# A change to a kernel

A Trainium2 kernel in raw Bass. Each change is traced through the code before it is run; then its result is given, and at the end why.

## The inputs

The reference program's inputs, by name, type and shape:

~~~text
L0_attn_x: float32 [2, 1024, 128]
L0_attn_w_qkv: float32 [128, 3072]
L0_attn_w_out: float32 [1024, 128]
L0_attn_b_out: float32 [128]
L0_attn_logit_scale: float32 [16, 1, 1]
L0_ffn_Wr: float32 [128, 8]
L0_ffn_W1: float32 [8, 128, 512]
L0_ffn_b1: float32 [8, 512]
L0_ffn_W2: float32 [8, 512, 128]
L0_ffn_b2: float32 [8, 128]
L0_c: float32 [2, 128]
L0_wmod: float32 [128, 768]
L1_attn_w_qkv: float32 [128, 3072]
L1_attn_w_o: float32 [1024, 128]
L1_attn_log_p: float32 [16, 1, 1]
L1_attn_log_a: float32 [16, 1, 1]
L1_attn_w1: float32 [32, 32]
L1_attn_b1: float32 [32]
L1_attn_w2: float32 [32, 16]
L1_attn_b2: float32 [16]
L1_ffn_router_weight: float32 [32, 128]
L1_ffn_e_score_correction_bias: float32 [32]
L1_ffn_gate_up_proj: float32 [32, 128, 128]
L1_ffn_down_proj: float32 [32, 128, 64]
L1_ffn_shared_gate: float32 [256, 128]
L1_ffn_shared_up: float32 [256, 128]
L1_ffn_shared_down: float32 [128, 256]
L1_c: float32 [2, 128]
L1_wmod: float32 [128, 768]
~~~

## The kernel

This version passes the check below. Parts that the changes do not touch are left out, as marked.

~~~python
from contextlib import ExitStack
import concourse.bass as bass
import numpy as np
from concourse import mybir
F32 = mybir.dt.float32
F16 = mybir.dt.float16
U32 = mybir.dt.uint32
ALU = mybir.AluOpType
ACT = mybir.ActivationFunctionType
AX = mybir.AxisListType
P = 128
B = 2
N = 1024
D = 128
H = 16
DH = 64
NT = N // P
# ... lines 18 to 26 left out
class Core:
# ... lines 28 to 35 left out
    def signals(self, names):
        out = []
        for n in names.split():
            if n not in self.named:
                self.named[n] = self.ctx.enter_context(self.nc.semaphore(n))
            out.append(self.named[n])
        return out
# ... lines 43 to 50 left out
def modulation(core, X, ident, tri, ones, expo, mod, gate, rows):
    nc, ins = core.nc, core.ins
    cond_in, rest_in, ones_made, condT_ready, modulated, act_step, dve_step = core.signals(
# ... lines 54 to 135 left out
def layer_norm(core, X, xT, ident, expo, shift, scale, bias_row=None, loads=None):
    nc = core.nc
    summed, averaged, centered, squared, sq_summed, powered, normed, biased, xhatT, evac = core.signals(
# ... lines 139 to 199 left out
def project_qkv(core, layer, b, xT, w_qkv, qT, kT, V, ident, extra, q_dram=None,
                load=None, weights=None, q_stored=None, qs=None):
    nc = core.nc
    (x_copied, q_made, k_made, v_made, v_out, squared_q, squared_k, dve_step, inverted, rooted, product,
     q_ready, k_ready, qT_made, kT_made, qT_out, kT_out, q_copied) = core.signals(
        "x_copied q_made k_made v_made v_out squared_q squared_k dve_step inverted rooted product "
        "q_ready k_ready qT_made kT_made qT_out kT_out q_copied")
    core.clear_signals()
    with ExitStack() as c:
# ... lines 209 to 229 left out
        if layer == 1:
            @block.gpsimd
            def _(pool):
                pool.sem_inc(q_ready, 1)
                pool.sem_inc(k_ready, 1)
# ... lines 235 to 279 left out
        def _(act):
# ... lines 281 to 284 left out
            def root(t, j):
                act.wait_ge(inverted, 2 * t + j + 1)
# ... lines 287 to 318 left out
            act.sem_inc(v_out, 2)
            act.sem_inc(kT_out, 2)
# ... lines 321 to 326 left out
        def _(dve):
            def normalize(t, j, first):
# ... lines 329 to 334 left out
                if j == 0:
                    nc.vector.reciprocal(rn[j][:, :], rn[j][:, :]).then_inc(dve_step, 1)
                    dve.wait_ge(dve_step, 5 * t + 3)
                    nc.vector.tensor_tensor(rn[j][:, :], rn[j][:, :], extra[:, :], op=ALU.mult).then_inc(inverted, 1)
                else:
                    nc.vector.reciprocal(rn[j][:, :], rn[j][:, :]).then_inc(inverted, 1)
# ... lines 341 to 362 left out
            def tile(t, first, last):
                step = normalize if layer == 0 else rotate
                step(t, 0, first)
# ... lines 366 to 368 left out
                step(t, 1, first)
            copy_x(0)
            if layer == 0:
                dve.sem_inc(q_ready, 1)
                dve.sem_inc(k_ready, 1)
# ... lines 374 to 377 left out
            if layer == 1:
                i = TILES[0]
# ... lines 380 to 385 left out
def cosine_attention(core, b, X, qT, kT, V, w_out, ones, room, gate, loads=None):
    nc = core.nc
    (s_made, exp_made, acc_step, sum_made, inv_made, pv_made, oT_out, y_made, y_scaled, x_done) = core.signals(
        "s_made exp_made acc_step sum_made inv_made pv_made oT_out y_made y_scaled x_done")
    core.clear_signals()
    RING, KB = 5, N // P
    groups = [(half, a) for half in range(N // BANK) for a in range(NP)]
    steps = [(g, kb) for g in range(len(groups)) for kb in range(KB)]
    Y_AT = 14
    with ExitStack() as c:
# ... lines 396 to 400 left out
        S = [core.psum(c, "ca_s", 2 * BANK) for _ in range(2)]
# ... lines 402 to 405 left out
        def added(n):
            g, kb = steps[n]
# ... lines 408 to 413 left out
        def _(pe):
            def scores(n):
                g, kb = steps[n]
# ... lines 417 to 424 left out
            def values(n):
                g, kb = steps[n]
                half, a = groups[g]
                pe.wait_ge(exp_made, n + 1)
                if kb == 0 and g >= 2:
                    pe.wait_ge(oT_out, g - 1)
# ... lines 431 to 433 left out
                last.then_inc(pv_made, 1)
# ... lines 435 to 442 left out
            def project(half):
                pe.wait_ge(oT_out, NP * (half + 1))
# ... lines 445 to 451 left out
                last.then_inc(y_made, 1)
            for n in range(0, len(steps) + 2, 2):
                if n < len(steps):
# ... lines 455 to 461 left out
                if n == len(steps) // 2 + Y_AT:
# ... lines 463 to 466 left out
        def _(act):
            for n, (g, kb) in enumerate(steps):
                act.wait_ge(s_made, n + 1)
                if n >= RING:
                    act.wait_ge(pv_made, n - RING + 1)
# ... lines 472 to 475 left out
        def _(dve):
            def accumulate(n):
                g, kb = steps[n]
# ... lines 479 to 485 left out
            def invert(g, part):
                at = slice(part * BANK // 2, (part + 1) * BANK // 2)
                if part == 0:
                    dve.wait_ge(sum_made, g + 1)
                    if g:
                        dve.wait_ge(oT_out, g)
                nc.vector.reciprocal(inv[:, at], sums[:, at]).then_inc(inv_made, 1)
            def normalize(g):
                half, a = groups[g]
                dve.wait_ge(inv_made, 2 * g + 2)
                dve.wait_ge(pv_made, KB * g + KB)
                nc.vector.tensor_tensor(oT[:, a, half * BANK:(half + 1) * BANK], O[g % 2][:, :], inv[:, :], op=ALU.mult).then_inc(oT_out, 1)
            def residual(half):
                dve.wait_ge(y_made, half + 1)
                if half:
                    dve.wait_ge(x_done, half)
# ... lines 502 to 505 left out
                nc.vector.tensor_tensor(rows, rows, yg[:, :, :], op=ALU.add).then_inc(x_done, 1)
            for n, (g, kb) in enumerate(steps):
# ... lines 508 to 513 left out
                if n == len(steps) // 2 + Y_AT + 7:
# ... lines 515 to 526 left out
        at = 0
# ... lines 528 to 578 left out
def first_experts(core, X, xT, ident, tri, ones, gate_fm, m0, slot_x, slot_y, router_in, experts_in, slots_zeroed, kerple, raw, second, second_dram, raw_in, second_stored):
    nc, ins = core.nc, core.ins
    kerple_in, par, b1k, b2k, w1k, kron1, kron2, hid_tab, score_tab = kerple
    (banked, banked_out, kerple_act, kerple_dve, tab_made, multiplied, logits_made, act_step, dve_step, pick_made, counts_made, spread_made, back_made, rows_made, gate_rows_made, b1_in,
     index_made, scattered0, scattered1, xs_in0, xs_in1, xs_in2, xs_in3, turned, turned_out, h_made, g_made,
     y_made, y_copied, y_stored0, y_stored1, y0_in, y1_in0, y1_in1, y1_in2, y1_in3, mixed) = core.signals(
        "banked banked_out kerple_act kerple_dve tab_made multiplied logits_made act_step dve_step pick_made counts_made spread_made back_made rows_made gate_rows_made b1_in "
        "index_made scattered0 scattered1 xs_in0 xs_in1 xs_in2 xs_in3 turned turned_out h_made g_made "
        "y_made y_copied y_stored0 y_stored1 y0_in y1_in0 y1_in1 y1_in2 y1_in3 mixed")
# ... lines 588 to 593 left out
    with ExitStack() as c:
# ... lines 595 to 629 left out
        def _(sp):
# ... lines 631 to 633 left out
            for k in range(TOP0):
# ... lines 635 to 639 left out
                if k == 0:
                    sp.wait_ge(banked_out, sum(copies))
# ... lines 642 to 663 left out
        def _(pe):
# ... lines 665 to 690 left out
            for n, (src, _) in enumerate(batches):
                if n >= 2:
                    pe.wait_ge(banked_out, sum(copies[:n - 1]))
# ... lines 694 to 698 left out
            for to, lo, hi in table:
                last = nc.tensor.matmul(to[:, 0:hi - lo], w1k[0:64, :], hid_tab[0:64, lo:hi], start=True, stop=True)
            last.then_inc(multiplied, 1)
            def turn(i):
                k, j = divmod(i, NB)
                pe.wait_ge(xs_in[2 * k + (4 * j + 3) // (NC // 2)], 16)
                if i < 2:
                    pe.wait_ge(banked_out, sum(copies))
# ... lines 707 to 720 left out
            def down(n, part):
# ... lines 722 to 729 left out
                if part == 2:
                    last.then_inc(y_made, 1)
# ... lines 732 to 745 left out
        def _(act):
# ... lines 747 to 764 left out
            for u in range(NU * FC):
                n, f = divmod(u, FC)
                act.wait_ge(h_made, u + 1)
                if n >= 2:
                    act.wait_ge(y_made, n - 1)
                nc.scalar.activation(G[u % GRING][:, :], Hp[u % 2][:, 0:CAP0], ACT.Gelu, bias=m0.b1[:, n % E0, f:f + 1]).then_inc(g_made, 1)
        @block.vector
        def _(dve):
# ... lines 773 to 792 left out
            def choose(k):
# ... lines 794 to 798 left out
                nc.vector.sem_inc(pick_made, 1)
            def place_rows(k):
# ... lines 801 to 814 left out
                nc.vector.sem_inc(index_made, 1)
# ... lines 816 to 831 left out
            nc.vector.sem_inc(index_made, 1)
# ... lines 833 to 838 left out
            for of, lo, hi in table:
                nc.vector.tensor_scalar(hid_tab[:, lo:hi], of[:, 0:hi - lo], b1k[:, 0:1], None, op0=ALU.add).then_inc(kerple_dve, 1)
            dve.wait_ge(experts_in, 48)
            made = 0
            for n in range(NU + 1):
# ... lines 844 to 848 left out
                if n >= 1:
                    x = (n - 1) % E0
                    base = m0.b2[:, x * D:(x + 1) * D]
                    dve.wait_ge(y_made, n)
                    nc.vector.tensor_tensor(ys[n - 1][:, :, :], Yp[(n - 1) % 2][:, 0:3 * D].rearrange("p (c d) -> p c d", d=D),
                                            base.unsqueeze(1).to_broadcast([P, 3, D]), op=ALU.add).then_inc(y_copied, 1)
# ... lines 855 to 866 left out
def add_transposed(nc, dve, X, Y, yT, back, gate_fm, y_out, yT_made, x_done):
# ... lines 868 to 871 left out
    for j in range(T // BANK):
        dve.wait_ge(yT_made, j + 1)
        rows = X[:, 4 * j:4 * j + 4, :]
        nc.vector.tensor_tensor(rows, rows, back[j][:, :].rearrange("p (t d) -> p t d", d=D), op=ALU.add).then_inc(x_done, 1)
# ... lines 876 to 883 left out
def second_experts(core, X, xT, wts_dram, ident, tri, ones, gate_fm, router, loaded, second, second_in):
    nc = core.nc
    guT, dnT, rwT, sgT, suT, sdT = second.guT, second.dnT, second.rwT, second.sgT, second.suT, second.sdT
    (logits_made, act_step, dve_step, pick_made, counts_made, w_made, wT_made, wT_out, stored,
     sg_made, su_made, s_silu, s_copied, s_prod, s_down,
     wb_in0, wb_in1, g_made, u_made, g_cut, u_cut, u_scaled, silu_made, prod_made, down_made, y_out, yT_made, x_done) = core.signals(
        "logits_made act_step dve_step pick_made counts_made w_made wT_made wT_out stored "
        "sg_made su_made s_silu s_copied s_prod s_down "
        "wb_in0 wb_in1 g_made u_made g_cut u_cut u_scaled silu_made prod_made down_made y_out yT_made x_done")
# ... lines 893 to 897 left out
    with ExitStack() as c:
# ... lines 899 to 1030 left out
        def _(dve):
# ... lines 1032 to 1039 left out
            then(nc.vector.tensor_tensor(v[:, :, :], score[:, :, :], router.bias[:, :].unsqueeze(1).to_broadcast([P, TT, E1]), op=ALU.add))
            for t in range(TT):
                nc.vector.max(top[:, t, :], v[:, t, :]).then_inc(dve_step, 1)
            done += TT
            dve.wait_ge(dve_step, done)
            eighth = top[:, :, TOP1 - 1:TOP1].to_broadcast([P, TT, E1])
            then(nc.vector.tensor_tensor(gt[:, :, :], v[:, :, :], eighth, op=ALU.is_gt))
            then(nc.vector.tensor_tensor(eq[:, :, :], v[:, :, :], eighth, op=ALU.is_equal))
            then(nc.vector.tensor_reduce(room[:, :], gt[:, :, :], axis=AX.X, op=ALU.add))
            then(nc.vector.tensor_scalar(room[:, :], room[:, :], -1.0, float(TOP1), op0=ALU.mult, op1=ALU.add))
            then(nc.vector.tensor_tensor_scan(flat(rk), router.reset_e[:, :], flat(eq), 0.0, op0=ALU.mult, op1=ALU.add))
            then(nc.vector.tensor_tensor(rk[:, :, :], rk[:, :, :], wide(room), op=ALU.is_le))
            then(nc.vector.tensor_tensor(eq[:, :, :], eq[:, :, :], rk[:, :, :], op=ALU.mult))
            then(nc.vector.tensor_tensor(byt(OH), eq[:, :, :], gt[:, :, :], op=ALU.add))
            nc.vector.sem_inc(pick_made, 1)
            then(nc.vector.tensor_tensor(w[:, :, :], score[:, :, :], byt(OH), op=ALU.mult))
            then(nc.vector.tensor_reduce(s[:, :], w[:, :, :], axis=AX.X, op=ALU.add))
            then(nc.vector.tensor_scalar(s[:, :], s[:, :], 1e-20, None, op0=ALU.add))
            then(nc.vector.reciprocal(r[:, :], s[:, :]))
            then(nc.vector.tensor_tensor(w[:, :, :], w[:, :, :], wide(r), op=ALU.mult))
            dve.wait_ge(counts_made, 1)
            then(nc.vector.tensor_copy(flat(TO), pst[:, :]))
            then(nc.vector.tensor_tensor_scan(flat(RK), router.reset_t[:, :], flat(TO), 0.0, op0=ALU.mult, op1=ALU.add))
            then(nc.vector.tensor_tensor(flat(RK), flat(RK), flat(TO), op=ALU.subtract))
            then(nc.vector.tensor_tensor(flat(RK), flat(RK), psc[:, :], op=ALU.add))
            then(nc.vector.tensor_scalar(flat(RK), flat(RK), float(CAP1), 2.5, op0=ALU.is_le, op1=ALU.mult))
            then(nc.vector.tensor_tensor(w[:, :, :], w[:, :, :], byt(RK), op=ALU.mult))
            nc.vector.sem_inc(w_made, 1)
            dve.wait_ge(s_prod, SHARED)
            for n, (m, j) in enumerate(units):
                dve.wait_ge(g_made, n + 1)
                if n >= R:
                    dve.wait_ge(silu_made, n - R + 1)
                nc.vector.tensor_scalar(g[n % R][:, :], Gp[n % R][:, :], LIMIT, None, op0=ALU.min).then_inc(g_cut, 1)
                dve.wait_ge(u_made, n + 1)
                if n >= R:
                    dve.wait_ge(prod_made, n - R + 1)
                nc.vector.tensor_scalar(u[n % R][:, :], Up[n % R][:, :], LIMIT, -LIMIT, op0=ALU.min, op1=ALU.max).then_inc(u_cut, 1)
                dve.wait_ge(u_cut, n + 1)
                dve.wait_ge(wb_in[m % 2], 32 * (m // 2 + 1))
                nc.vector.tensor_tensor(u[n % R][:, :], u[n % R][:, :], WB[m % 2][:, j * BANK:(j + 1) * BANK],
                                        op=ALU.mult).then_inc(u_scaled, 1)
                dve.wait_ge(u_scaled, n + 1)
                dve.wait_ge(silu_made, n + 1)
                if n >= R:
                    dve.wait_ge(down_made, n - R + 1)
                else:
                    dve.wait_ge(s_down, SHARED)
                nc.vector.tensor_tensor(h[n % R][:, :], u[n % R][:, :], a[n % R][:, :], op=ALU.mult).then_inc(prod_made, 1)
            dve.wait_ge(down_made, len(units))
            add_transposed(nc, dve, X, Y, yT, Gp + Up, gate_fm, y_out, yT_made, x_done)
NG = 16
QA, QQ = 2, 4
ORIGIN = N
TABLE = ORIGIN + P
HID = 2 * H
QR = P // NG
TILES = [i for m in range(NT // 2) for i in (NT // 2 - 1 - m, NT // 2 + m)]
ROW = N + P
def load_kerple(core, sp, loaded, par, b1, b2, w1k, kron1, kron2, hid_tab, score_tab):
    nc, ins = core.nc, core.ins
    w1, w2 = ins["L1_attn_w1"], ins["L1_attn_w2"]
    with nc.allow_non_contiguous_dma(reason="a few small weights"):
        for q in range(QQ):
            cols = slice(HID * q, HID * (q + 1))
            for a in range(QA):
                lo = 64 * a + H * q
                sp.dma_start(kron1[lo:lo + H, cols], w1[0:H, :]).then_inc(loaded, 16)
            sp.dma_start(w1k[H * q:H * (q + 1), cols], w1[H:2 * H, :]).then_inc(loaded, 16)
            sp.dma_start(kron2[cols, H * q:H * (q + 1)], w2).then_inc(loaded, 16)
            sp.dma_start(b1[cols, :], ins["L1_attn_b1"].rearrange("(m a) -> m a", a=1)).then_inc(loaded, 16)
        for r in range(P // H):
            rows = slice(H * r, H * (r + 1))
            sp.dma_start(par[rows, 0:1], ins["L1_attn_log_p"].rearrange("h a c -> h (a c)")).then_inc(loaded, 16)
            sp.dma_start(par[rows, 1:2], ins["L1_attn_log_a"].rearrange("h a c -> h (a c)")).then_inc(loaded, 16)
            sp.dma_start(b2[rows, 0:1], ins["L1_attn_b2"].rearrange("(h a) -> h a", a=1)).then_inc(loaded, 16)
    sp.dma_start(hid_tab[:, :], ins["const_dist"]).then_inc(loaded, 16)
    sp.dma_start(score_tab[:, :], ins["const_mask"]).then_inc(loaded, 16)
def refined_attention(core, b, X, arena, kT, V, w_out, ident, gate, qs, q_stored, q_dram, kron1, kron2, hid_tab, score_tab, spare):
    nc = core.nc
    SLOTS, LAG = 6, 4
    f_in = core.signals("f_in0 f_in1")
    (q_in, q_spread, s_made, hp_read, h_made, gelu_made, r_made, padded, kerple_added, f_made, max_step,
     max_made, p_made, inverted, p_normed, z_made, z_out, pv_made, oT_out, y_made, x_step, x_done) = core.signals(
        "q_in q_spread s_made hp_read h_made gelu_made r_made padded kerple_added f_made max_step "
        "max_made p_made inverted p_normed z_made z_out pv_made oT_out y_made x_step x_done")
    core.clear_signals()
    length = [(i + 1) * P for i in TILES]
    base = [0 if k % 2 == 0 else ROW - length[k] for k in range(NT)]
    HG = NG // 2
    chunks = [[(at, min(BANK, length[k] - at), min(4, BANK // min(BANK, length[k] - at))) for at in range(0, length[k], BANK)]
              for k in range(NT)]
    def width(k, g):
        m = chunks[k][-1][2]
        return TILES[k] * P + QR * (g // m * m + m)
    units = [(k, g, m, at, min(w, width(k, g) - at)) for k in range(NT) for g4 in range(0, NG, 4)
             for at, w, m in chunks[k] for g in range(g4, g4 + 4, m)]
    U = len(units)
    of_tile = [[n for n, u in enumerate(units) if u[0] == k] for k in range(NT)]
    entries = [(k, f, at, min(w, width(k, HG * f + HG - 1) - at), pair) for k in range(NT) for f in range(2)
               for at, w, m in chunks[k] for pair in ((0, 4), (1, 5), (2, 6), (3, 7))]
    J = len(entries)
    entry0 = [sum(x[0] < k for x in entries) for k in range(NT + 1)]
    needs = [max(j for j, x in enumerate(entries) if (x[0], x[1], x[2]) == (k, g // HG, at)) for k, g, m, at, w in units]
    sizes = [(4, 4, 5, 3) if length[k] > 6 * P else (4, 4, 4, 4) if length[k] > BANK else (7, 6, 3) if length[k] > 2 * P else (10, 6) if length[k] > P else (NG,)
             for k in range(NT)]
    behind = [LAG + (4 if length[k] > BANK else 5 if length[k] > P else 6) for k in range(NT)]
    steps, unit_step, ends, turns, value_blocks, o_at, y_at = [], [], {}, [], [], [], []
    entry = 0
    entry_step = []
    def add_entry():
        nonlocal entry
# ... lines 1152 to 1171 stand in the diff
        for size in sizes[k]:
            hi = lo + size
            last = unit_step[max(n for n in of_tile[k] if units[n][1] < hi)]
            ends[last] = (k, lo, hi)
            rate = 2 if hi == NG else 1
            begin = max(begin, last + behind[k] + 2)
            pieces = [(k, g, c) for g in range(lo, hi) for c in range(0, length[k] // P, 4)]
            turns += [(begin + i // rate, *x) for i, x in enumerate(pieces)]
            begin = turns[-1][0] + 1
            lo = hi
        blocks = [(begin + jb // 3, k, jb) for jb in range(length[k] // P)]
        value_blocks += blocks
        o_at.append(blocks[-1][0])
        y_at.append(o_at[-1] + 1)
    END = max(y_at) + 2
    turns_before = [sum(x[1] < k for x in turns) for k in range(NT + 1)]
    at_step = lambda m, kind: steps[m][1] if m < len(steps) and steps[m] and steps[m][0] == kind else None
    spread_at = {max(entry_step[entry0[k]] - 3, entry_step[entry0[k] - 1] + 1): k for k in range(1, NT)}
    zeroed = [(k, g) for k, g, m, at, w in units if at + w == width(k, g) for g in range(g, g + m) if width(k, g) < length[k]]
    refined_at = {m + LAG: n for n, m in enumerate(unit_step)}
    with ExitStack() as c:
        work = core.sbuf(c, "work", [P, SLOTS, N])
        own = core.sbuf(c, "stage", [P, 2 * BANK])
        stage = (own, spare)
        mx = core.sbuf(c, "mx", [P, 2, 2, NG])
        nmax = core.sbuf(c, "nmax", [P, 2, NG])
        esum = core.sbuf(c, "esum", [P, 2, NG])
        yg = core.sbuf(c, "yg", [P, D])
        PS = core.psum(c, "ps", 8 * BANK)
        bank = lambda n: PS[:, n * BANK:(n + 1) * BANK]
        block = c.enter_context(nc.Block())
        rows = arena[:, :].rearrange("p (g j) -> p g j", g=NG)
        def F(n):
            k, g, m, at, w = units[n]
            return rows[:, g:g + m, base[k] + at:base[k] + at + w]
        row = lambda k, g: rows[:, g, base[k]:base[k] + width(k, g)]
        hs = lambda n: work[:, n % SLOTS, :]
        oT = lambda k: rows[:, HG:HG + NP, base[k]:base[k] + P]
        front = [m for m in range(len(steps)) if steps[m]]
        place = {m: i for i, m in enumerate(front)}
        hp = lambda m, a: bank(2 * (place[m] % 2) + a)
        rp = bank(4)
        z = lambda t: bank(5 + t % 3)
        O = lambda half: bank(6 + half)
        y = bank(5)
        @block.sync
        def _(sp):
            sp.wait_ge(q_stored, 16 * NT * (b + 1))
            for j, (k, f, at, w, pair) in enumerate(entries):
                if j == entry0[k] and k:
# ... lines 1222 to 1229 stand in the diff
                for x, a in enumerate(pair):
                    sp.dma_start(rows[a:a + P - NP + 1:NP, HG * f:HG * f + HG, base[k] + at:base[k] + at + w],
                                 stage[j % 2][:, x * BANK:x * BANK + w]).then_inc(f_in[j % 2], 16)
        @block.tensor
        def _(pe):
            def scores(m, j):
                k, f, at, w, pair = entries[j]
                if place[m] >= 2:
                    pe.wait_ge(hp_read, 2 * (place[m] - 1))
                if j == entry0[k] and k:
                    pe.wait_ge(q_spread, 2 * k)
                for x, a in enumerate(pair):
                    last = nc.tensor.matmul(hp(m, x)[:, 0:w], qs[:, a, f, :], kT[:, a, at:at + w], start=True, stop=True)
                last.then_inc(s_made, 1)
            def hidden(m, n):
                k, g, groups, at, w = units[n]
                if place[m] >= 2:
                    pe.wait_ge(hp_read, 2 * (place[m] - 1))
                if n == 0 or needs[n] > max(needs[:n]):
                    for s in range(2):
                        landed = (needs[n] + 2 - s) // 2
                        if landed:
                            pe.wait_ge(f_in[s], 32 * landed)
                for a in range(QA):
                    half = slice(64 * a, 64 * a + 64)
                    last = nc.tensor.matmul(hp(m, a)[:, 0:groups * w].rearrange("p (g w) -> p g w", g=groups), kron1[half, :],
                                            F(n)[half, :, :], start=True, stop=True)
                last.then_inc(h_made, 1)
            def refine(n):
                w = units[n][2] * units[n][4]
                pe.wait_ge(gelu_made, n + 1)
                if n:
                    pe.wait_ge(f_made, n)
                for a in range(QA):
                    last = nc.tensor.matmul(rp[64 * a:64 * a + 64, 0:w], kron2[:, 0:64], hs(n)[:, a * BANK:a * BANK + w],
                                            start=True, stop=True)
                last.then_inc(r_made, 1)
            def transpose(t):
                _, k, g, c0 = turns[t]
                pe.wait_ge(p_normed, NG * k + g + 1)
                pe.wait_ge(padded, sum(x <= (k, g) for x in zeroed))
                if t >= 3:
                    pe.wait_ge(z_out, t - 2)
                if k and t < turns_before[k] + 3:
                    pe.wait_ge(oT_out, 2 * k)
                    pe.wait_ge(x_step, k)
                for c in range(c0, min(c0 + 4, length[k] // P)):
                    at = base[k] + c * P
                    last = nc.tensor.transpose(z(t)[:, (c - c0) * P:(c - c0 + 1) * P], rows[:, g, at:at + P], ident[:, :])
                last.then_inc(z_made, 1)
            def values(k, jb):
                if jb == 0:
                    pe.wait_ge(z_out, turns_before[k + 1])
                blocks = length[k] // P
                at = base[k] + jb * P
                for h in range(H):
                    j = h // 2
# ... lines 1287 to 1294 stand in the diff
                    last = nc.tensor.matmul(y[:, 0:D], oT(k)[:, j, :], w_out[:, j, :], start=(j == 0), stop=(j == NP - 1))
                last.then_inc(y_made, 1)
            for m in range(END):
                if at_step(m, "H") is not None:
                    hidden(m, at_step(m, "H"))
                if at_step(m, "S") is not None:
                    scores(m, at_step(m, "S"))
                if m in refined_at:
                    refine(refined_at[m])
                for step, k, jb in value_blocks:
                    if step == m:
                        values(k, jb)
                for t in range(len(turns)):
                    if turns[t][0] == m:
                        transpose(t)
                if m in y_at:
                    project(y_at.index(m))
        @block.scalar
        def _(act):
            def gelu(m, n):
                w = units[n][2] * units[n][4]
                act.wait_ge(hp_read, 2 * (place[m] + 1))
                h2 = hs(n).rearrange("p (a w) -> p a w", a=QA)[:, :, 0:w]
                nc.scalar.activation(h2, h2, ACT.Gelu).then_inc(gelu_made, 1)
            def exponential(k, g):
                act.wait_ge(max_made, NG * k + g + 1)
                nc.scalar.activation(row(k, g), row(k, g), ACT.Exp, bias=nmax[:, k % 2, g:g + 1],
                                     accum_out=esum[:, k % 2, g:g + 1]).then_inc(p_made, 1)
            def transposed_out(t):
                _, k, g, c0 = turns[t]
                blocks = min(4, length[k] // P - c0)
                act.wait_ge(z_made, t + 1)
                at = base[k] + c0 * P
# ... lines 1328 to 1334 stand in the diff
            for m in range(END):
                if at_step(m, "H") is not None:
                    gelu(m, at_step(m, "H"))
                for t in range(len(turns)):
                    if turns[t][0] == m:
                        transposed_out(t)
                if m - LAG - 1 in ends:
                    k, lo, hi = ends[m - LAG - 1]
                    for g in range(lo, hi):
                        exponential(k, g)
                if m in o_at:
                    heads_out(o_at.index(m))
        @block.gpsimd
        def _(pool):
            def add_kerple(n):
                k, g0, m, at, w = units[n]
                pool.wait_ge(h_made, n + 1)
                for g in range(g0, g0 + m):
                    end = base[k] + at + w
                    if (k, g) in zeroed and at + w == width(k, g):
                        nc.gpsimd.memset(rows[:, g, end:base[k] + length[k]], 0.0).then_inc(padded, 1)
                    start = ORIGIN - (TILES[k] * P + QR * g) + at
                    f = rows[:, g, base[k] + at:end]
                    last = nc.gpsimd.tensor_tensor(f, f, score_tab[:, start:start + w], op=ALU.add)
                last.then_inc(kerple_added, 1)
            for m in range(END):
                if at_step(m, "H") is not None:
                    add_kerple(at_step(m, "H"))
        @block.vector
        def _(dve):
            max_steps = 0
            def score_out(m, j):
                k, w = entries[j][0], entries[j][3]
                dve.wait_ge(s_made, j + 1)
                if k and j == entry0[k]:
                    dve.wait_ge(q_spread, 2 * k)
                if j >= 2:
                    dve.wait_ge(f_in[j % 2], 32 * (j // 2))
                pieces = lambda t: t.rearrange("p (x w) -> p x w", x=2)[:, :, 0:w]
                at = 2 * BANK * (place[m] % 2)
                nc.vector.tensor_scalar(pieces(stage[j % 2][:, :]), pieces(PS[:, at:at + 2 * BANK]), DH ** -0.5, None,
                                        op0=ALU.mult).then_inc(hp_read, 2)
            def spread(k):
                dve.wait_ge(q_in, 16 * k)
                dve.wait_ge(s_made, entry0[k])
                for e in range(2):
                    r = slice(DH * e, DH * e + DH)
                    nc.vector.tensor_copy(qs[r, :, :, :].rearrange("p a f (r s g) -> p (a f r) s g", s=2, g=HG)[:, :, e, :],
                                          stage[0][r, :].rearrange("p (x g) -> p x g", g=HG)).then_inc(q_spread, 1)
            def hidden(m, n):
                k, g, groups, at, w = units[n]
                dve.wait_ge(h_made, n + 1)
                if n >= SLOTS:
                    dve.wait_ge(r_made, n - SLOTS + 1)
                for a in range(QA):
                    for i in range(groups):
                        start = ORIGIN - (TILES[k] * P + QR * (g + i) + QR // QA * a) + at
                        last = nc.vector.tensor_tensor(hs(n)[:, a * BANK + i * w:a * BANK + i * w + w], hp(m, a)[:, i * w:i * w + w],
                                                       hid_tab[:, start:start + w], op=ALU.add)
                    last.then_inc(hp_read, 1)
            def refined(n):
                k, g, groups, at, w = units[n]
                dve.wait_ge(r_made, n + 1)
                dve.wait_ge(kerple_added, n + 1)
                for i in range(groups):
                    f = rows[:, g + i, base[k] + at:base[k] + at + w]
                    last = nc.vector.tensor_tensor_reduce(out=f, in0=rp[:, i * w:i * w + w], in1=f, scale=1.0, scalar=2 * NEG,
                                                          op0=ALU.add, op1=ALU.max,
                                                          accum_out=mx[:, k % 2, int(at > 0), g + i:g + i + 1])
                last.then_inc(f_made, 1)
            def maxima(m):
                nonlocal max_steps
                k, lo, hi = ends[m]
                gs = slice(lo, hi)
                dve.wait_ge(f_made, at_step(m, "H") + 1)
                if length[k] > BANK:
                    nc.vector.tensor_tensor(mx[:, k % 2, 0, gs], mx[:, k % 2, 0, gs], mx[:, k % 2, 1, gs], op=ALU.max).then_inc(max_step, 1)
                    max_steps += 1
                    dve.wait_ge(max_step, max_steps)
                nc.vector.tensor_scalar(nmax[:, k % 2, gs], mx[:, k % 2, 0, gs], -1.0, None, op0=ALU.mult).then_inc(max_made, hi - lo)
            def invert(k, lo, hi):
                dve.wait_ge(p_made, NG * k + hi)
                nc.vector.reciprocal(esum[:, k % 2, lo:hi], esum[:, k % 2, lo:hi]).then_inc(inverted, hi - lo)
                dve.wait_ge(inverted, NG * k + hi)
# ... lines 1419 to 1425 stand in the diff
            def residual(k):
                dve.wait_ge(y_made, k + 1)
                if k:
                    dve.wait_ge(x_done, k)
                nc.vector.tensor_tensor(yg[:, :], y[:, 0:D], gate[:, b, :], op=ALU.mult).then_inc(x_step, 1)
                dve.wait_ge(x_step, k + 1)
                x = X[:, TILES[k] + b * NT, :]
                nc.vector.tensor_tensor(x, x, yg[:, :], op=ALU.add).then_inc(x_done, 1)
            for m in range(END):
                if at_step(m, "H") is not None:
                    hidden(m, at_step(m, "H"))
                if at_step(m, "S") is not None:
                    score_out(m, at_step(m, "S"))
                if m - 1 in y_at:
                    residual(y_at.index(m - 1))
                if m in refined_at:
                    refined(refined_at[m])
                    if m - LAG in ends:
                        maxima(m - LAG)
                for part in range(2):
                    for last, (k, lo, hi) in ends.items():
                        if last + behind[k] + part == m:
                            middle = (lo + hi + 1) // 2
                            if part == 0:
                                invert(k, lo, hi)
                            for g in range(lo, middle) if part == 0 else range(middle, hi):
                                normalize(k, g)
                if m in o_at:
                    heads_out(o_at.index(m))
                if m + 1 in spread_at:
                    spread(spread_at[m + 1])
def host_constants():
    reset = np.ones((1, E1 * TT), np.float32)
    reset[:, ::TT] = 0.0
    reset_e = np.ones((1, E1 * TT), np.float32)
    reset_e[:, ::E1] = 0.0
    behind = (np.arange(P) // H).reshape(P, 1) + ORIGIN - np.arange(TABLE)[None]
    freq = (np.float32(1.0) / np.float32(10000.0) ** (np.arange(0, DH, 2, dtype=np.float32) / np.float32(DH))).astype(np.float32)
    angle = np.outer(np.arange(N, dtype=np.float32), freq).astype(np.float32)
    tiles = lambda t: np.ascontiguousarray(t.reshape(NT, P, DH // 2).transpose(1, 0, 2).astype(np.float32))
    return {
        "const_dist": np.abs(behind).astype(np.float32),
        "const_mask": np.where(behind < 0, NEG, 0.0).astype(np.float32),
        "const_cos": tiles(np.cos(angle)),
        "const_sin": tiles(np.sin(angle)),
        "const_reset_e": reset_e,
        "const_ident": np.eye(P, dtype=np.float32),
        "const_tri": np.triu(np.ones((P, P), np.float32)),
        "const_reset": reset,
        "const_trash": (HALF0 + np.arange(TT, dtype=np.float32).reshape(1, TT) * P
                        + np.arange(P, dtype=np.float32).reshape(P, 1)).astype(np.float32),
        "const_rev": np.arange(E0, 0, -1, dtype=np.float32)[None],
    }
def program(nc, ins, out, stages="01234"):
    with ExitStack() as ctx:
        core = Core(nc, ctx, ins)
        sb = lambda n, s: core.sbuf(ctx, n, s)
        kerple_in, weights_in, raw_in, q_stored, router_in, experts_in, slots_zeroed, router2_in, second_stored, second_in = (
            ctx.enter_context(nc.semaphore(n))
            for n in ("kerple_in", "weights_in", "raw_in", "q_stored", "router_in", "experts_in", "slots_zeroed", "router2_in", "second_stored", "second_in"))
        X = sb("X", [P, TT, D])
        xT = sb("xT", [P, T])
        ident = sb("ident", [P, P])
        expo = sb("expo", [P, 1])
        mod = sb("mod", [P, 2, 6, B])
        gate = sb("gate", [P, 2, B, D])
        tri, ones = sb("tri", [P, P]), sb("ones", [P, P])
        q_dram = nc.dram_tensor("queries", (P, NP, N), F32, kind="Internal").ap()
        wts_dram = nc.dram_tensor("expert_weights", (E1, T), F32, kind="Internal").ap()
        slot_x = [nc.dram_tensor(f"slot_rows_{k}", (HALF0 + T, D), F32, kind="Internal").ap() for k in range(TOP0)]
        slot_y = [nc.dram_tensor(f"slot_results_{k}", (HALF0, D), F32, kind="Internal").ap() for k in range(TOP0)]
        second_dram = nc.dram_tensor("second_weights", (P, SecondWeights.COLS), F32, kind="Internal").ap()
        zero = sb("zero", [P, D])
        kron1, kron2, w1k = sb("kron1", [P, P]), sb("kron2", [P, 64]), sb("w1k", [P, P])
        par, b2, b1 = sb("par", [P, 2]), sb("kb2", [P, 2]), sb("kb1", [P, 1])
        hid_tab, score_tab = sb("hid_tab", [P, TABLE]), sb("score_tab", [P, TABLE])
        kerple = (kerple_in, par, b1, b2, w1k, kron1, kron2, hid_tab, score_tab)
        with ExitStack() as c:
            sc = lambda n, s: core.sbuf(c, n, s)
            rows = sc("rows", [P, B, D])
            modulation(core, X, ident, tri, ones, expo, mod, gate, rows)
            if "0" in stages:
# ... lines 1508 to 1518 left out
                clipped, scaled, room_step, zero_made, zeroed = core.signals("clipped scaled room_step zero_made zeroed")
                core.clear_signals()
                with nc.Block() as block:
# ... lines 1522 to 1531 left out
                    def _(dve):
# ... lines 1533 to 1538 left out
                        pair = hscale[:, :].rearrange("p (a s) -> p a s", s=2)
                        nc.vector.tensor_tensor(room[:, :].unsqueeze(2), pair[:, :, 0:1], pair[:, :, 1:2], op=ALU.max).then_inc(room_step, 1)
# ... lines 1541 to 1603 left out
        stored, = core.signals("stored")
# ... lines 1605 to 1620 left out
~~~

## The check

Each version is built for the chip and then run in the instruction-level simulator with its race detector on. The run must end, and the outputs must be finite and agree with the reference within bounds. A version can fail by a data race, a semaphore race, a deadlock, NaN or inf, wrong values, a read of memory that it has not written, or a refusal by the build. The simulator fills memory that was never written with NaN and refuses most reads of bytes that still belong to an earlier tile.

## Change 1, to the kernel above

~~~diff
--- before.py
+++ after.py
@@ -1152,20 +1152,33 @@
         steps.append(("S", entry))
         entry_step.append(len(steps) - 1)
         entry += 1
-    def open_entries(k):
-        if entry and entry == entry0[k + 1] and entry < J and len(steps) < entry_step[-1] + 5:
-            return entry
-        return entry0[min(k + 2, NT)] if k < 1 or len(steps) > o_at[k - 1] else entry0[k + 1]
+    def blocks_to(k):
+        return sum(i + 1 for i in TILES[:k])
+    def freed_by(j):
+        K, f, at, w, pair = entries[j]
+        lo, hi = base[K] + at, base[K] + at + w
+        return max([jb for jb in range(TILES[K - 2] + 1) if base[K - 2] + jb * P < hi and base[K - 2] + (jb + 1) * P > lo], default=-1)
+    def may_add(k):
+        if entry == J or entries[entry][0] > k + 1:
+            return False
+        K, f = entries[entry][0:2]
+        if entry and entry == entry0[K] and len(steps) < entry_step[-1] + 5:
+            return False
+        if K < 2:
+            return True
+        if f:
+            return len(steps) > y_at[K - 2]
+        return len(steps) > max([step for step, kk, jb in value_blocks if kk == K - 2 and jb <= freed_by(entry)], default=-1)
     for k in range(NT):
         for n in of_tile[k]:
             while entry <= needs[n]:
-                if entry < open_entries(k - 1 if entries[entry][0] == k else k):
+                if may_add(k):
                     add_entry()
                 else:
                     steps.append(None)
             steps.append(("H", n))
             unit_step.append(len(steps) - 1)
-            if entry < open_entries(k):
+            if may_add(k):
                 add_entry()
         begin = y_at[-1] + 1 if k else 0
         lo = 0
@@ -1222,8 +1235,8 @@
                     sp.wait_ge(f_in[0], 32 * (j // 2))
                     sp.dma_start(stage[0][:, :].rearrange("p (a q) -> p a q", q=P),
                                  q_dram[:, :, TILES[k] * P:(TILES[k] + 1) * P]).then_inc(q_in, 16)
-                if j == entry0[k] and k >= 2:
-                    sp.wait_ge(pv_made, k - 1)
+                if k >= 2 and (j == entry0[k] or freed_by(j) > freed_by(j - 1)):
+                    sp.wait_ge(pv_made, blocks_to(k - 2) + freed_by(j) + 1)
                 if f and k >= 2 and entries[j - 1][1] == 0:
                     sp.wait_ge(y_made, k - 1)
                 sp.wait_ge(hp_read, 2 * (place[entry_step[j]] + 1))
@@ -1287,8 +1300,7 @@
                     last = nc.tensor.matmul(O(j // 4)[DH * (h % 2):DH * (h % 2) + DH, (j % 4) * P:(j % 4 + 1) * P],
                                             V[:, jb, h, :], rows[:, :, at + QR * h:at + QR * (h + 1)],
                                             start=(jb == 0 and j % 4 == 0), stop=(jb == blocks - 1), skip_group_check=True)
-                if jb == blocks - 1:
-                    last.then_inc(pv_made, 1)
+                last.then_inc(pv_made, 1)
             def project(k):
                 pe.wait_ge(oT_out, 2 * k + 2)
                 for j in range(NP):
@@ -1328,7 +1340,7 @@
                 nc.scalar.activation(rows[:, g, at:at + blocks * P].rearrange("p (c h r) -> p c h r", h=H, r=QR),
                                      z(t)[:, 0:blocks * P].rearrange("p (c r h) -> p c h r", h=H, r=QR), ACT.Copy).then_inc(z_out, 1)
             def heads_out(k):
-                act.wait_ge(pv_made, k + 1)
+                act.wait_ge(pv_made, blocks_to(k + 1))
                 if k:
                     act.wait_ge(y_made, k)
                 nc.scalar.activation(oT(k)[:, 0:4, :], O(0).rearrange("p (j q) -> p j q", q=P), ACT.Copy).then_inc(oT_out, 1)
@@ -1419,7 +1431,7 @@
             def normalize(k, g):
                 nc.vector.tensor_scalar(row(k, g), row(k, g), esum[:, k % 2, g:g + 1], None, op0=ALU.mult).then_inc(p_normed, 1)
             def heads_out(k):
-                dve.wait_ge(pv_made, k + 1)
+                dve.wait_ge(pv_made, blocks_to(k + 1))
                 if k:
                     dve.wait_ge(y_made, k)
                 nc.vector.tensor_copy(oT(k)[:, 4:8, :], O(1).rearrange("p (j q) -> p j q", q=P)).then_inc(oT_out, 1)
~~~

### Trace

1. Hunks in order.
 - The scheduler drops `open_entries` and gains `blocks_to`, `freed_by` and `may_add`. `freed_by` and `may_add` place the "S" steps of each tile's score entries.
 - SP replaces `pv_made, k - 1` with `blocks_to(k - 2) + freed_by(j) + 1`, checked again when `freed_by` grows.
 - PE `values` now increments `pv_made` once per block.
 - ACT and DVE `heads_out` wait for `blocks_to(k + 1)`.
 - No buffer, bank, operand or shape changes.

2. Constants: NT=8 and TILES=[3,4,2,5,1,6,0,7]. The lengths are 512, 640, 384, 768, 256, 896, 128, 1024. ROW=1152, so the bases are 0, 512, 0, 384, 0, 256, 0, 128. Adjacent tiles are disjoint: tile 2 has 0..384 and tile 3 has 384..1152; tile 6 has 0..128 and tile 7 has 128..1152.

3. Do the new counts match the increments? `values(k, jb)` runs for jb in range(length[k] // P), which is TILES[k]+1 trips, each with one increment on its last matmul. The totals after each tile are 4, 9, 12, 18, 20, 27, 28, 36. `blocks_to(k + 1)` gives 4 for k=0, 18 for k=3 and 36 for k=7. All three kinds of waiter were changed, and every increment comes from PE. The Trainium skill's tensor engine page says matmuls start and complete in program order, so a count identifies a block. The counts agree.

4. Does `freed_by` name every block under a DMA?
 - K=2, f=0: w = width(2,7) = 256+64 = 320. Columns 0..320 touch blocks 0..2 of tile 0, so `freed_by` is 2 and the wait is 0+2+1=3.
 - K=3, at=0: columns 384..896. Tile 1 starts at 512, so jb 0..2 and the wait is 4+3=7. Columns 384..512 belonged to tile 0, whose four blocks are inside that count.
 - K=3, at=512: width(3,7)=704, so w=192 and the columns are 896..1088. jb reaches 4 and the wait is 9.
 - K=7: at=0 covers 128..640 and gives jb 2; at=512 reaches jb 6, so the wait is 20+7=27, all of tile 5.
 
 Every K overlaps tile K-2, so the default -1 is never used.

5. Does a block's count release every reader of its columns? `values` reads `rows[:, :, at + QR * h:at + QR * (h + 1)]` for h=0..15 with QR=8, the whole 128 columns, before the increment. Exp, normalize, transposes and the ACT copy back touched them earlier. Block 0 waits `z_out, turns_before[k + 1]`, and each transpose waited for `p_normed` and `padded`. Later blocks read other columns. Nothing still needs the freed block.

6. Could an early DMA strike `oT(K-2)`? It lies in groups 8..15 at base[K-2]. The f=0 DMA writes groups 0..7. The first f=1 entry still waits `y_made, k - 1`, and SP is in program order, so later f=1 entries follow it. For K=7, `y_made` at 6 means tile 5 has been projected. Tile K's even or odd neighbour keeps its `oT` in disjoint columns. This holds for both halves.

7. Is an SP wait missing when `freed_by` drops back at f=1? The f=1, at=0 entry has a smaller `freed_by` than the previous entry, so there is no new wait. SP has already passed the higher f=0 count. The widest f=1 entry ends in the same last block, because width(k,15) stays in block TILES[k] and width(k,7) is 64 columns into it. Closed.

8. The Pool memset writes `end` to `base[k] + length[k]`, possibly beyond the DMA's width. It waits `h_made`, whose PE instruction waited for the f_in counts of `needs[n]`. That entry's DMA waited for the last block it touches. For K=2 the DMA ends at 320 and the memset at 384, both in block 2, count 3. Bases are multiples of 128, so blocks line up. Ordered.

9. Does a DMA wait for a `values` that PE issues after something needing the DMA? For f=0, `may_add` demands len(steps) strictly above the steps of the named blocks; the S step gets index len(steps). So `values` is at step s < m. The hidden that needs the entry is later than m. For f=1 the S step is beyond `y_at[K - 2]`, where PE issues `project`. DVE `score_out(m, j)` waits for DMA j-2, whose PE blocks are at steps below that of j-2. These depend on transposes and normalizations at earlier steps. Every wait points to an earlier step, or to PE's earlier work in the same step. No cycle.

10. Can the scheduling loop stall or index badly? `entry == J` is tested before `entries[entry]`. When `may_add` is called for k, K is at most k+1, so y_at[K-2] is at most y_at[k-1], already appended. Each refusal in the while loop appends None, so both length thresholds are eventually passed. The entry demanded there belongs to tile k, so the k+1 limit does not refuse it for ever. `freed_by(j - 1)` is evaluated only when j is not entry0, so it remains in the same K. The build reaches its end.

11. Spread of queries: the first entry of tile K still needs five steps after the previous entry. The key max(step-3, previous+1) falls before it and after the last entry of K-1. SP loads stage[0] before its new `pv_made` wait, so `q_in` is not held behind that wait. entry0 values are multiples of 8, so the stage parity holds. `score_out` waits `q_spread`.

12. Do earlier tiles upset the parity buffers or cumulative counts? `inverted` and `p_normed` need tile order. The tightest change is tile 6 (behind 10) to tile 7 (behind 8): tile 7's first range has 4 groups × 2 chunks, eight unit steps, over the two-step difference plus the second part. Tile 4 (9) to 5 (8) also has eight units. `mx`, `nmax` and `esum` at K%2 are reused only after `values` for K-2 has begun, after its inversion and normalization; DVE order and `max_made` carry this to ACT.

13. `f_in` with two DMAs in flight: the Trainium skill's DMA page warns that a shared semaphore can fill from a later DMA. Entry j+2 waits for `hp_read` of its own `score_out`, which waited for 32·(j//2 + 1), i.e. entry j complete. The two DMAs of one entry are counted together at 32. No mix arises.

14. PSUM: O and y use banks 5..7 and z the same banks. Turns still begin at `y_at[-1] + 1` or later, with `oT_out` and `x_step` waits at the first three transposes of each tile after the first. The more frequent increment does not alter these. The hp banks go by `place`, computed from the new steps, with the `hp_read` waits derived from it.

15. The riskiest new access is the f=0 DMA into columns of tile K-2 while PE still reads that tile's later blocks. It is closed by `sp.wait_ge(pv_made, blocks_to(k - 2) + freed_by(j) + 1)`, with block-aligned bases. The schedule side is closed by the strict comparison in `may_add`. No fault is found; the forecast is that the check passes.

Verdict before the run: it passes the check (chance of passing: 88 in 100).

### Result

The version passed the check. It also gave the right result on a Trainium2 chip.

## Why change 1 passed

A near version failed with a data race:

~~~text
PsumBankConflict: PSUM bank conflict (core 0): Activation READ(ps_210) and the earlier PE WRITE(ps_210) both use PSUM bank 6, partitions 0-31, and nothing orders them: the earlier instruction is PE instruction #2453 and engine Activation is only synchronized with PE instructions through #2444.
Prior Instruction I-7411 :  PE Matmult out=[dt.float32@ps_210_set+3456:[[4096, 64], [1, 128]]] in=[dt.float32@arena_180_set+432:[[18432, 128], [1152, 16], [1, 8]], dt.float32@V_182_set+3456:[[8192, 128], [1, 64]]] start_tensor_calc=False stop_tensor_calc=True tile_size=(128, 64) tile_position=(0, 0) 
[cut]
~~~

From that version to this one (the hunks that bear on the fault; one other is left out):

~~~diff
--- before.py
+++ after.py
@@ -1153,4 +1153,6 @@
         entry_step.append(len(steps) - 1)
         entry += 1
+    def blocks_to(k):
+        return sum(i + 1 for i in TILES[:k])
     def freed_by(j):
         K, f, at, w, pair = entries[j]
@@ -1235,5 +1237,5 @@
                                  q_dram[:, :, TILES[k] * P:(TILES[k] + 1) * P]).then_inc(q_in, 16)
                 if k >= 2 and (j == entry0[k] or freed_by(j) > freed_by(j - 1)):
-                    sp.wait_ge(pv_block, sum(TILES[kk] + 1 for kk in range(k - 2)) + freed_by(j) + 1)
+                    sp.wait_ge(pv_made, blocks_to(k - 2) + freed_by(j) + 1)
                 if f and k >= 2 and entries[j - 1][1] == 0:
                     sp.wait_ge(y_made, k - 1)
@@ -1299,7 +1301,5 @@
                                             V[:, jb, h, :], rows[:, :, at + QR * h:at + QR * (h + 1)],
                                             start=(jb == 0 and j % 4 == 0), stop=(jb == blocks - 1), skip_group_check=True)
-                last.then_inc(pv_block, 1)
-                if jb == blocks - 1:
-                    pe.sem_inc(pv_made, 1)
+                last.then_inc(pv_made, 1)
             def project(k):
                 pe.wait_ge(oT_out, 2 * k + 2)
@@ -1341,5 +1341,5 @@
                                      z(t)[:, 0:blocks * P].rearrange("p (c r h) -> p c h r", h=H, r=QR), ACT.Copy).then_inc(z_out, 1)
             def heads_out(k):
-                act.wait_ge(pv_made, k + 1)
+                act.wait_ge(pv_made, blocks_to(k + 1))
                 if k:
                     act.wait_ge(y_made, k)
@@ -1432,5 +1432,5 @@
                 nc.vector.tensor_scalar(row(k, g), row(k, g), esum[:, k % 2, g:g + 1], None, op0=ALU.mult).then_inc(p_normed, 1)
             def heads_out(k):
-                dve.wait_ge(pv_made, k + 1)
+                dve.wait_ge(pv_made, blocks_to(k + 1))
                 if k:
                     dve.wait_ge(y_made, k)
~~~

The easiest break is the signal that frees `O(0)` and `O(1)` for the two `heads_out` copies. It holds because `last.then_inc(pv_made, 1)` sits on the block's last matmul. The blocks per tile are 4, 5, 3, 6, 2, 7, 1, 8, so `blocks_to(k + 1)` is reached only when tile k's last block completes: 4 for k=0, 36 for k=7. The same count serves the early DMA through `blocks_to(k - 2) + freed_by(j) + 1`.

The near version moved the matmul's increment to `pv_block` and raised `pv_made` with a separate `pe.sem_inc(pv_made, 1)`. Its message names PE Matmult #2453 writing `ps_210_set+3456`. That is 6·512+384, in bank 6, with the V offset 3456 = 3·1024+6·64: tile 0, jb=3, h=6. ACT reads that bank in `heads_out` and is ordered only through #2444.

The deciding rule is in the Trainium skill's PSUM page: a sequencer-only increment waits for dispatch, not completion, so with no drain or covering wait before it the increment must be attached to the producing matmul or a later one. The message agrees. The DVE copy of `O(1)` had the same wait; its race is likely but not run.

The trace in hindsight. The forecast was right. Steps 3 and 4 decided it: the block counts match the increments and waits, and each increment is carried by a matmul that completes in program order. Step 12 is false: "The tightest change is tile 6 (behind 10) to tile 7 (behind 8)". That one has eight unit steps less two, a margin of 6. Tile 0 (behind 9) to tile 1 (behind 8) has 4+1=5 unit steps less one, a margin of 4; order still holds there. Step 3 did not set out the attached increment against a separate one, which is where the near version failed. The pass agrees with steps 9 and 10 that the new placement neither hangs nor stalls. The last sentence but one of step 9 is too wide: `gelu` on ACT waits for the `hp_read` that DVE raises in the same step; DVE's `hidden` there waits on PE and does not wait for that `gelu`, so no cycle follows. Steps 4 and 6 take BANK as 512 and NP as 8, whose definitions stand in left-out lines; the printed bank offsets and the `oT(k)[:, 4:8, :]` copy agree with them.

To carry over. When a completion count on PE is split or merged, check that each increment a PSUM reader waits for is attached to the last matmul itself, not to a separate `sem_inc` after it with no drain or covering wait between, and that every waiter uses the new counts.
